# A change to a kernel

A Trainium2 kernel in raw Bass. Each change is traced through the code before it is run; then its result is given, and at the end why.

## The inputs

From the reference program:

~~~python
kernel_name = 'mk_adaln_d1_jaxref_r4_69b49a'
~~~

The reference program's inputs, by name, type and shape:

~~~text
L0_attn_out: float32 [4, 2048, 256]
L0_attn_Ww: float32 [256, 256]
L0_attn_Wr: float32 [256, 256]
L0_attn_decay: float32 [4]
L0_attn_log_alpha: float32 [4]
L0_ffn_w1_w: float32 [1024, 256]
L0_ffn_w1_s: float32 [1024]
L0_ffn_w2_w: float32 [1024, 256]
L0_ffn_w2_s: float32 [1024]
L0_ffn_h1_w: float32 [1024, 1024]
L0_ffn_h1_s: float32 [1024]
L0_ffn_h2_w: float32 [1024, 1024]
L0_ffn_h2_s: float32 [1024]
L0_ffn_w3_w: float32 [256, 1024]
L0_ffn_w3_s: float32 [256]
L0_c: float32 [4, 256]
L0_wmod: float32 [256, 1536]
~~~

## The kernel

This version passes the check below. Parts that the changes do not touch are left out, as marked.

~~~python
from contextlib import ExitStack
import numpy as np
import concourse.bass as bass
from concourse import mybir
F32 = mybir.dt.float32
F32R = mybir.dt.float32r
I32 = mybir.dt.int32
U16 = mybir.dt.uint16
ACT = mybir.ActivationFunctionType
ALU = mybir.AluOpType
AX = mybir.AxisListType
P = 128
B, T, D = 4, 2048, 256
H, DH, C = 4, 64, 64
HID = 1024
KT = D // P
HK = HID // P
NB = B // 2
NP = NB * (H // 2)
STEPS = T // C
TOK = NB * P
HB = C // 2
SB = 8
FS = SB - 1
MASKS = 3
PASS = 12
EPS = 1e-5
# ... lines 28 to 31 left out
BLOCKS = BLK_W3 + HK * KT
SLOT = 8
SLOTS = BLOCKS // SLOT
UNIT_SLOTS = 2
CO_E, CO_DIST, CO_ID = 0, 1, 2
CO_FIRST = CO_ID + P
CO_EYE = CO_FIRST
CO_SUB = CO_EYE + SB
CO_MASK = CO_SUB + HB // SB
CO_BLK = CO_MASK + MASKS * C
CO_UP = CO_BLK + 2
CO_TURN = CO_UP + C
CO_ROW = CO_TURN + P
CO_UNIT = CO_ROW + P
CO_N = CO_UNIT + HB
CHECKS = {0: (0,), 1: (1, 2), 2: (3,), 3: (4, 5, 6, 7), 4: (8, 9), 5: (10,)}
WARM_START, WARM_NORM, WARM_COLS, WARM_LINK, WARM_JUMP = 3, 1, 2, 1, 4
ROUNDS_ACT = {2: (4, 5)} | {3 + k: (6 + k,) for k in range(11)}
ROUNDS_POOL = {0: (0, 2), 1: (1, 3)} | {5 + k: (17 + k,) for k in range(5)}
# ... lines 51 to 68 left out
def half(k):
    return slice(C * k, C * k + C)
def adaln_block(nc, x, wts, wv, wr, wmod, cT, scales, s3, decay, const, out):
    with ExitStack() as ctx:
        def sb(name, shape, dt=F32, c=ctx):
            return c.enter_context(nc.sbuf_tensor(name, [P] + list(shape), dt))
        def sem(name):
            return ctx.enter_context(nc.semaphore(name))
        def sems(name, n):
            return [sem(f"{name}{i}") for i in range(n)]
        main(nc, ctx, sb, sem, sems, x, wts, wv, wr, wmod, cT, scales, s3, decay, const, out)
def main(nc, ctx, sb, sem, sems, x, wts, wv, wr, wmod, cT, scales, s3, decay, const, out):
    pow_dram = nc.dram_tensor("decay_powers", (P, H), F32, kind="Internal").ap()
    duo = [ctx.enter_context(nc.psum_tensor(f"duo{i}", [P, 2, 512], F32)) for i in range(2)]
    solo = [ctx.enter_context(nc.psum_tensor(f"solo{i}", [P, 512], F32)) for i in range(2)]
    mlp = [ctx.enter_context(nc.psum_tensor(f"mlp{i}", [P, 512], F32)) for i in range(2)]
# ... lines 85 to 101 left out
    flag_i = sb("flag_i", [1], I32)
    state = sb("state", [NP, 2, DH])
    rT = [sb(f"rT{i}", [NP, 2, C + 1]) for i in range(2)]
    xin = sb("xin", [NB, D])
# ... lines 106 to 109 left out
    NPAIR = H // 2
    DEC_PAIR, DEC_ALL, DEC_ALPHA = slice(0, NPAIR), slice(NPAIR, NPAIR + H), slice(NPAIR + H, NPAIR + H + NPAIR)
# ... lines 112 to 157 left out
    rg = sb("rg", [NP, 2, C])
    near, cross, far = (sb(k, [2, NP, C]) for k in ("near", "cross", "far"))
    low = sb("low", [2 * NP, SB])
    sub = sb("sub", [2 * NP, SB])
# ... lines 162 to 188 left out
    h_mid, h_ready, sq_ready, ss_ready = sem("h_mid"), sem("h_ready"), sem("sq_ready"), sem("ss_ready")
    ss_floor, rinv_ready, r_ready, gah_ready, base_ready = (sem(k) for k in (
        "ss_floor", "rinv_ready", "r_ready", "gah_ready", "base_ready"))
    hT_full, hT_ready, rT_full, rT_ready = (sem(k) for k in ("hT_full", "hT_ready", "rT_full", "rT_ready"))
    v_full, v_ready, kg_ready = sem("v_full"), sem("v_ready"), sem("kg_ready")
    keys_in, last_in = sem("keys_in"), sem("last_in")
    gram_full, intra_ready, rg_ready = sem("gram_full"), sem("intra_ready"), sem("rg_ready")
    gram_ready, silu_loaded = sems("gram_ready", 2), sem("silu_loaded")
    near_ready, cross_ready, far_ready = sem("near_ready"), sem("cross_ready"), sem("far_ready")
    low_ready, sub_ready, term_ready = sem("low_ready"), sems("sub_ready", FS), sems("term_ready", FS - 1)
    inv_ready, inv_t_ready, inv_moved, diag_ready = sem("inv_ready"), sem("inv_t_ready"), sem("inv_moved"), sem("diag_ready")
    step_full, step_ready, square_turned, square_ready = (sem(k) for k in (
        "step_full", "step_ready", "square_turned", "square_ready"))
    first_full, first_ready, rest_full = sem("first_full"), sem("first_ready"), sem("rest_full")
    mi_full, mi_ready, own_full, own_ready = sem("mi_full"), sem("mi_ready"), sem("own_full"), sem("own_ready")
    pred_full, inter_full, u_ready, vn_full, vn_ready, ds_full, state_ready = (sem(k) for k in (
        "pred_full", "inter_full", "u_ready", "vn_full", "vn_ready", "ds_full", "state_ready"))
    state_decayed = sem("state_decayed")
    o_state_ready, oT_ready, ao_full, ao_scaled, x1_ready = sem("o_state_ready"), sem("oT_ready"), sem("ao_full"), sem("ao_scaled"), sem("x1_ready")
    ln2_stats, ln2_mv, ln2_ve, ln2_rstd, xn2_ready = (sem(k) for k in (
        "ln2_stats", "ln2_mv", "ln2_ve", "ln2_rstd", "xn2_ready"))
    h2T_full, h2_ready, xh_ready, xl_ready = sem("h2T_full"), sem("h2_ready"), sem("xh_ready"), sem("xl_ready")
    l_full, l_act, l_ready = sems("l_full", 3), sems("l_act", 3), sems("l_ready", 3)
    prod_ready, l1_hi = sem("prod_ready"), sem("l1_hi")
    y_full, y_mid, y_ready = sems("y_full", NB), sems("y_mid", NB), sem("y_ready")
    y_out = sem("y_out")
    y_last = sems("y_last", NB)
    w_in = sem("w_in")
    y_half = sems("y_half", NB)
    layers = [(name, m, 0) for name in ("l1", "l2", "l3") for m in range(HK)]
    late = [("l3", m, 0) for m in range(HK)]
    def listed(first, columns, between):
        items = list(first)
        for item in columns:
            items += [item] + between.get(item[:2], [])
        return items
    mixed = listed([("rg", 0, 0), ("start", 0, 1)], late + layers[:2 * HK], {
        ("l3", 0): [("norm2", 0, 0)],
        ("l3", 1): [("values", 0, 1), ("pred", 0, 0), ("gram", 0, 1), ("turn", 0, 0), ("intra", 0, 1), ("u", 0, 0)],
        ("l3", 2): [("fs", 0, 1)],
        ("l3", 3): [("fs", 1, 1)],
        ("l3", 4): [("fs", 2, 1)],
        ("l3", 5): [("ln2", 0, 0), ("fs", 3, 1)],
        ("l3", 6): [("ln2", 1, 0), ("expand", 0, 1)],
        ("l3", 7): [("parts", 0, 0), ("silu", 0, 0), ("y", 0, 0), ("y", 1, 0)],
        ("l1", 7): [("lead", 0, 0), ("far", 0, 1), ("stats", 0, 2)],
        ("l2", 0): [("old", 0, 0), ("norm", 0, 2)],
        ("l2", 1): [("keys", 0, 0)],
        ("l2", 2): [("join", 0, 0), ("square", 0, 2)],
        ("l2", 3): [("length", 0, 2)],
        ("l2", 4): [("n", 3, 1), ("state", 0, 0)],
        ("l2", 5): [("unit", 0, 2)],
        ("l2", 6): [("attn_out", 0, 0), ("residual", 0, 2)],
    })
    alone = [(*item, 0) if len(item) == 2 else item for item in (
        ("check", 0), ("warm", WARM_NORM), ("start", 0), ("warm", WARM_NORM), ("tables", 0), ("start_r", 0), ("masks", 0), ("ready", 0), ("check", 1), ("gram", 0),
        ("heads", 0), ("check", 2), ("values", 0), ("cols", 0), ("warm", WARM_COLS), ("check", 3), ("intra", 0), ("fs", 0), ("fs", 1), ("fs", 2), ("fs", 3), ("expand", 0), ("far", 0),
        ("heads", 1), ("n", 1), ("stats", 0, 1), ("warm", WARM_LINK), ("n", 2), ("cols", 1), ("warm", WARM_LINK), ("n", 3), ("spread", 0),
        ("round", 0), ("round", 1), ("warm", WARM_LINK), ("norm", 0, 1), ("keys", 0), ("wr", 0), ("square", 0, 1), ("length", 0, 1),
        ("solve", 0), ("gates", 0), ("solve", 1), ("start", 0, 1), ("check", 4), ("residual", 0), ("state", 0), ("unit", 0, 1), ("attn_out", 0),
        ("start_r", 0, 1), ("gram", 1, 1), ("check", 5), ("values", 0, 1), ("pred", 0, 1))]
    opening = [(*item, 0) for item in (
        ("norm2", 0), ("turn", 0), ("flag", 0), ("ln2", 0), ("ln2", 1), ("fs", 0), ("flag", 1), ("warm", WARM_JUMP), ("sweep", 1), ("parts", 0), ("intra", 0), ("u", 0),
        ("residual", 0), ("rg", 0), ("round", 2), ("silu", 0))]
    second = listed([], layers[:2 * HK], {
        ("l1", 0): [("sweep", 2, 0)],
        ("l1", 2): [("sweep", 3, 0)],
        ("l1", 4): [("sweep", 4, 0)],
        ("l1", 7): [("sweep", 5, 0), ("sweep", 6, 0), ("expand", 0, 0), ("far", 0, 0)],
        ("l2", 0): [("round", 3, 0), ("n", 1, 0), ("stats", 0, 1)],
        ("l2", 1): [("round", 4, 0), ("n", 2, 0), ("norm", 0, 1)],
        ("l2", 2): [("n", 3, 0), ("round", 5, 0), ("keys", 0, 0), ("square", 0, 1)],
        ("l2", 3): [("solve", 0, 0), ("round", 6, 0), ("length", 0, 1)],
        ("l2", 4): [("old", 0, 0), ("solve", 1, 0), ("round", 7, 0), ("unit", 0, 1)],
        ("l2", 5): [("state", 0, 0), ("round", 8, 0)],
        ("l2", 6): [("round", 9, 0), ("attn_out", 0, 0), ("start", 0, 1), ("rg", 0, 1)],
        ("l2", 7): [("round", 10, 0), ("values", 0, 1), ("norm2", 0, 1), ("gram", 0, 1), ("intra", 0, 1), ("residual", 0, 1)],
    })
    third = listed([], late + layers[:2 * HK], {
        ("l3", 0): [("round", 11, 0), ("fs", 0, 0)],
        ("l3", 1): [("round", 12, 0), ("pred", 0, 0), ("turn", 0, 0), ("u", 0, 0), ("fs", 1, 0)],
        ("l3", 2): [("round", 13, 0), ("fs", 2, 0)],
        ("l3", 3): [("fs", 3, 0)],
        ("l3", 4): [("ln2", 0, 0), ("expand", 0, 0), ("stats", 0, 1)],
        ("l3", 5): [("ln2", 1, 0)],
        ("l3", 6): [("n", 1, 0), ("far", 0, 0), ("norm", 0, 1), ("residual", 0, 1), ("square", 0, 1)],
        ("l3", 7): [("parts", 0, 0), ("silu", 0, 0), ("length", 0, 1), ("n", 2, 0), ("y", 0, 0), ("unit", 0, 1), ("y", 1, 0), ("n", 3, 0)],
        ("l1", 0): [("start", 0, 1)],
        ("l1", 2): [("gram", 0, 1), ("intra", 0, 1)],
        ("l1", 7): [("solve", 0, 0), ("fs", 0, 1), ("fs", 1, 1)],
        ("l2", 0): [("old", 0, 0), ("values", 0, 1), ("keys", 0, 0), ("fs", 2, 1)],
        ("l2", 1): [("solve", 1, 0), ("fs", 3, 1), ("expand", 0, 1), ("stats", 0, 2)],
        ("l2", 2): [("state", 0, 0), ("norm", 0, 2)],
        ("l2", 3): [("far", 0, 1), ("n", 1, 1), ("square", 0, 2)],
        ("l2", 4): [("length", 0, 2), ("attn_out", 0, 0), ("residual", 0, 2)],
        ("l2", 5): [("n", 2, 1), ("unit", 0, 2)],
        ("l2", 7): [("n", 3, 1)],
    })
    def low_halves(words):
        return words.bitcast(U16).rearrange("p (n two) -> p two n", two=2)[:, 0, :]
    def walk(part, n, g, items):
        for name, k, ahead in items:
            a = n + ahead
            if isinstance(n, int):
                if (name, k, ahead) in late or name == "y":
                    happens = 2 <= n <= STEPS + 1
                elif name in ("l1", "l2", "norm2", "turn", "ln2", "parts", "silu"):
                    happens = 1 <= n <= STEPS
                else:
                    happens = a < STEPS
                if not happens:
                    continue
            part(name, k, a, (g + ahead) % 2)
    def of_step(name, k, n):
        return n - 1 if name == "l3" else n
    def begun(n, items):
        if items is mixed:
            return min(n + 2, STEPS) if isinstance(n, int) else n + 2
        return 3 if items is third else n + 1
    def first_step(step):
        step(0, 0, alone)
        step(1, 1, opening)
    def run(eng, step):
        step(1, 1, second)
        step(2, 0, third)
        passes = (STEPS - 5) // PASS
        with nc.Fori(0, passes, engines=(eng.engine,), hint_back_edge=True) as i:
            for j in range(PASS):
                step(PASS * i + 3 + j, (3 + j) % 2, mixed)
        for n in range(3 + PASS * passes, STEPS + 2):
            step(n, n % 2, mixed)
    def after(eng, semaphore, value):
        if not isinstance(value, int) or value > 0:
            eng.wait_ge(semaphore, value)
    def tokens(dram, c, t):
        rows = slice(t * C, (t + 1) * C) if isinstance(t, int) else bass.ds(t * C, C)
        return dram[c::2, rows, :].rearrange("b p d -> p b d")
    def second_one(a):
        return isinstance(a, int) and a == 1
    def x_of(a):
        return y if second_one(a) else xin
    def h_of(a):
        return x1[1] if second_one(a) else h
    def turned_h(a):
        return mlp[0][:] if second_one(a) else duo[0][:, 0, :]
    def turned_r(a):
        return mlp[1][:] if second_one(a) else duo[0][:, 1, :]
    def grams(a, e):
        bank = mlp[e] if second_one(a) else duo[1][:, e, :]
        return bank[:, 0:NP * (C + 1)].rearrange("p (q n) -> p q n", n=C + 1)
    gated = [mlp[0], mlp[1], solo[0]]
    def nth(n, k):
        return HK * n - (HK - 1 - k)
    blocks = [(q, c, e) for q in range(NP) for c, e in ((0, 0), (1, 1), (0, 1), (1, 0))]
    quarters = [(e, q, c, i) for e in range(2) for q in range(NP) for c in range(2) for i in range(2)]
    def quarter(c, i):
        return slice(C * c + HB * i, C * c + HB * i + HB)
    def of_head(ap):
        return ap.rearrange("p (k n) -> p k n", n=HB)
    pair_of = [(b, hp) for b in range(NB) for hp in range(H // 2)]
    UNITS = 3 * HK + 2 * NB
    unit = {key[:2]: u for u, key in enumerate(layers)} | {("y", b): 3 * HK + 2 * b for b in range(NB)}
    def units_done(m, u):
        return UNITS * m - (UNITS - 1 - u)
    def store_last(eng, c):
        for b in range(NB):
            eng.wait_ge(y_last[b], 1)
            eng.dma_start(tokens(out, c, STEPS - 1)[:, b:b + 1, :], y[half(c), b:b + 1, :]).then_inc(y_out, 16)
    with nc.Block() as block:
        @block.sync
        def _(sp):
            def load(parts):
                for dst, blk, count in parts:
                    sp.dma_start(w_full[:, dst:dst + count, :],
                                 wts[blk // SLOT].rearrange("p (b n) -> p b n", n=P)[:, blk % SLOT:blk % SLOT + count, :]).then_inc(w_in, 32 // len(parts))
            def load_layers(m):
                for k in range(HK):
                    if k == 0:
                        after(sp, y_full[NB - 1], m - 1)
# ... lines 368 to 376 left out
            def load_late(m):
                for k in range(HK):
                    if k == 0:
                        sp.wait_ge(l_full[1], nth(m, HK - 1))
                    else:
                        sp.wait_ge(l_full[2], nth(m, k - 1))
                    load([(0, BLK_H2 + HK * k, HK)])
            def load_last(m):
                for k in range(NB):
                    if k == 0:
                        sp.wait_ge(l_full[2], nth(m, HK - 1))
                    else:
                        sp.wait_ge(y_full[k - 1], m)
                    load([(0, BLK_W3, SLOT)])
                    sp.wait_ge(y_half[k], m)
                    load([(0, BLK_W3 + SLOT, SLOT)])
            def program(general):
                run(sp, lambda *args: step(general, *args))
            def keys(p):
                kg_rows = kg[p][:].rearrange("p (b q) e d -> p b (q e d)", b=NB)
                for c in range(2):
                    sp.dma_start(kg_rows[C * c + 1:C * c + C], r[C * c:C * c + C - 1]).then_inc(keys_in, 16)
                    sp.dma_start(kg_rows[C * c:C * c + 1], last[C * c:C * c + 1]).then_inc(keys_in, 16)
            def last_token(n):
                sp.wait_ge(keys_in, 64 * (n + 1))
                for c in range(2):
                    sp.dma_start(last[C * c:C * c + 1], r[C * c + C - 1:C * c + C]).then_inc(last_in, 16)
            def move_inverse(a):
                sp.wait_ge(inv_t_ready, a + 1)
                for c in range(2):
                    sp.dma_start(first_inv_t[half(1 - c)], square_t[half(c)]).then_inc(inv_moved, 16)
            def load_tokens(t):
                for c in range(2):
                    sp.dma_start(xin[half(c)], tokens(x, c, t)).then_inc(x_in, 16)
            def attention(a, p):
                sp.wait_ge(base_ready, a + 1)
                if not isinstance(a, int) or a + 1 < STEPS:
                    load_tokens(a + 1)
                sp.wait_ge(r_ready, a + 1)
                keys(p)
                last_token(a)
            def step(general, n, g, items):
# ... lines 419 to 421 left out
                if whole or 2 <= n <= STEPS + 1:
                    if general:
                        load_late(n - 1)
                        load_last(n - 1)
                    if items is third:
                        attention(n + 1, 1 - g)
                    if items is mixed and (whole or n + 1 < STEPS):
# ... lines 429 to 471 left out
        def _(pool):
            def rsqrt(dst, src, done):
                pool.tensor_tensor(dst[:], src[:], minus_half[:, 0:src.shape[1]], ALU.pow).then_inc(done, 1)
            def stats(a):
                pool.wait_ge(ln1_ve, a + 1)
                rsqrt(rstd1, ve1, ln1_rstd)
            def length(a):
                pool.wait_ge(ss_floor, a + 1)
                rsqrt(rinv, ssm, rinv_ready)
            def masked(dst, mask, e):
                return pool.tensor_tensor(dst[:, e].rearrange("p (b q) n -> p b (q n)", b=NB),
                                          gram[:, e].rearrange("p (b q) n -> p b (q n)", b=NB),
                                          level_mask[:, mask, e].rearrange("p q n -> p (q n)").unsqueeze(1).to_broadcast([P, NB, P]), ALU.mult)
            def step(n, g, items):
                def part(name, k, a, p):
# ... lines 487 to 492 left out
                    if name == "ready":
                        pool.wait_ge(near_tables, 1)
                    if name == "stats":
                        stats(a)
                    if name == "length":
                        length(a)
                    if name == "residual":
                        if items is alone:
                            pool.wait_ge(gates_ready, NB)
# ... lines 502 to 516 left out
                    if name == "gram":
# ... lines 518 to 523 left out
                        ins.then_inc(cross_ready, 1)
                    if name == "l1":
                        pool.wait_ge(l1_hi, nth(n, k))
                        pool.tensor_tensor(act_lo[0][:, k, :], full[k % 3][:], act_hi[0][:, k, :].bitcast(F32), ALU.subtract).then_inc(l_ready[0], 1)
                    if name == "far":
                        if items is alone:
                            pool.wait_ge(inv_ready, now)
                        after(pool, mi_full, a)
                        for e in range(2):
                            ins = masked(far, 2, e)
                        ins.then_inc(far_ready, 1)
                    if (name == "lead" or name == "solve" and k == 0) and items is not alone:
                        pool.wait_ge(inter_full, a)
                        by_head = state[:].rearrange("p (b q) c d -> p b q (c d)", b=NB)
                        pool.tensor_tensor(by_head, by_head, chunk_decay[:].unsqueeze(1).unsqueeze(3).to_broadcast([P, NB, H // 2, 2 * DH]),
                                           ALU.mult).then_inc(state_decayed, 1)
# ... lines 540 to 557 left out
            pool.wait_ge(pool_done, 4)
            stats(0)
            pool.tensor_tensor(chunk_decay[:], gam[:, DEC_PAIR], chunk_decay[:], ALU.pow).then_inc(pool_done, 1)
            length(0)
            pool.wait_ge(pool_done, 5)
            first_step(step)
            run(pool, step)
        @block.scalar
        def _(act):
            def block_diagonal(a):
                act.wait_ge(rest_full, a + 1)
                after(act, own_full, a)
                after(act, mi_full, a)
                for i in range(2):
                    ins = act.activation(diag[:, :, HB * i:HB * (i + 1)], of_head(duo[1][:, 1, 0:2 * NP * HB]), ACT.Copy, scale=con[:, CO_BLK + i:CO_BLK + i + 1])
                ins.then_inc(diag_ready, 1)
            def new_values(a):
                act.wait_ge(vn_full, a + 1)
                act.copy(vn[:].rearrange("p q e n -> p (q e n)"), solo[1][:]).then_inc(vn_ready, 1)
            def step(n, g, items):
                def part(name, k, a, p):
# ... lines 579 to 616 left out
                    if name == "n" and k == 3:
                        block_diagonal(a)
                    if name == "lead" or name == "solve" and k == 0:
                        act.wait_ge(own_full, now)
                        act.copy(vn[:].rearrange("p q e n -> p (q e n)"), solo[1][:]).then_inc(own_ready, 1)
                        act.wait_ge(mi_full, now)
                        act.activation(mi[:].rearrange("p k n -> p (k n)"), duo[0][:, 1, 2 * NP * HB:4 * NP * HB], ACT.Copy, scale=-1.0).then_inc(mi_ready, 1)
                    if name == "old":
                        act.wait_ge(inter_full, a)
                        act.copy(o_state[:].rearrange("p (b q) n -> p b (q n)", b=NB), duo[1][:, :, NP * DH:2 * NP * DH]).then_inc(o_state_ready, 1)
                    if name == "join" or name == "solve" and k == 1:
                        new_values(a)
                    if name == "ln2":
# ... lines 630 to 635 left out
                        ins.then_inc(h2_ready, 1)
                    if name == "silu":
                        after(act, silu_loaded, n - 1)
                        act.activation(unused[:], con[:, CO_E:CO_E + 1], ACT.Silu).then_inc(silu_loaded, 1)
                    if name == "l1":
                        act.wait_ge(l_full[0], nth(n, k))
                        if k >= 2:
# ... lines 643 to 645 left out
                        for j in ([k - 1] if k > 0 else []) + ([k] if k == HK - 1 else []):
                            act.wait_ge(prod_ready, nth(n, j))
                            act.copy(act_hi[0][:, j, :], full[j % 3][:]).then_inc(l1_hi, 1)
                    if name in ("l2", "l3"):
                        layer, m = (1 if name == "l2" else 2), of_step(name, k, n)
                        act.wait_ge(l_full[layer], nth(m, k))
# ... lines 652 to 682 left out
        def _(dve):
            def norm_stats(src, st, mv, ve, count, stats_done, mv_done, ve_done, first=const_in):
                for b in range(NB):
                    ins = dve.bn_stats(st[:, b, :], src[:, b, :])
                ins.then_inc(stats_done, 1)
                dve.wait_ge(first, 16)
                dve.wait_ge(stats_done, count)
                for b in range(NB):
                    ins = dve.bn_aggr(mv[:, b, :], st[:, b, :])
                ins.then_inc(mv_done, 1)
                dve.wait_ge(mv_done, count)
                dve.tensor_scalar(ve[:], mv[:, :, 1], EPS, None, ALU.add).then_inc(ve_done, 1)
            def norm(name, nxt):
                a = nxt - 1
                if name == "stats":
                    if second_one(a):
                        dve.wait_ge(x_next, 32)
                    else:
                        dve.wait_ge(x_in, 32 * nxt - 32 if not isinstance(a, int) or a > 1 else 32)
                    norm_stats(x_of(a), st1, mv1, ve1, nxt, ln1_stats, ln1_mv, ln1_ve, first_in if isinstance(a, int) and a == 0 else const_in)
                if name == "norm":
                    dve.wait_ge(ln1_rstd, nxt)
                    if not second_one(a):
# ... lines 706 to 713 left out
                    ins.then_inc(h_ready, 1)
                if name == "square":
                    dve.wait_ge(h_ready, nxt)
                    after(dve, last_in, 32 * (nxt - 1))
# ... lines 718 to 721 left out
                    dve.tensor_scalar(ssm[:], ss[:], 1e-24, None, ALU.max).then_inc(ss_floor, 1)
                if name == "unit":
                    dve.wait_ge(rinv_ready, nxt)
                    dve.tensor_tensor(r[:].rearrange("p b (h d) -> p (b h) d", h=H), h_of(a)[:].rearrange("p b (h d) -> p (b h) d", h=H),
                                      rinv[:].unsqueeze(2).to_broadcast([P, NB * H, DH]), ALU.mult).then_inc(r_ready, 1)
            def first_part(a):
                dve.wait_ge(first_full, a + 1)
                dve.transpose(square_t[:].rearrange("p k n -> p (k n)"), duo[1][:, 0, 0:2 * NP * HB]).then_inc(square_turned, 1)
                dve.tensor_tensor(first_two[:], first_inv_t, of_head(duo[1][:, 0, 2 * NP * HB:4 * NP * HB]), ALU.subtract).then_inc(first_ready, 1)
                dve.wait_ge(const_in, 16)
                dve.wait_ge(square_turned, a + 1)
                dve.tensor_tensor(square_t[:], square_t[:], con[:, CO_UNIT:CO_UNIT + HB].unsqueeze(1).to_broadcast([P, 2 * NP, HB]),
                                  ALU.add).then_inc(square_ready, 1)
            def step_part(a):
                dve.wait_ge(step_full, a + 1)
                dve.tensor_copy(step_nt[:].rearrange("p k n -> p (k n)"), duo[0][:, 0, 0:2 * NP * HB])
                dve.transpose(step_n.rearrange("p k n -> p (k n)"), duo[0][:, 0, 0:2 * NP * HB]).then_inc(step_ready, 1)
            def step(n, g, items):
                def low_part(layer, k):
                    dve.tensor_tensor(act_lo[layer % 2][:, k, :], full[k % 2][:], act_hi[layer % 2][:, k, :].bitcast(F32),
                                      ALU.subtract).then_inc(l_ready[layer], 1)
                def part(name, k, a, p):
                    now = a + 1
                    if name in ("stats", "norm", "square", "unit"):
                        norm(name, now)
                    if name == "tables":
                        tables()
# ... lines 749 to 780 left out
                    if name == "u":
# ... lines 782 to 784 left out
                        dve.tensor_tensor(by_head, by_head, duo[0][:, :, 0:NP * DH].rearrange("p e (q d) -> p e q d", q=NP), ALU.subtract).then_inc(u_ready, 1)
                    if name == "fs" and k == 0:
                        dve.wait_ge(near_ready, now)
                        dve.tensor_reduce(low[:], near[:].rearrange("p e q (a n) -> p (e q) n a", n=SB), AX.X, ALU.add).then_inc(low_ready, 1)
# ... lines 789 to 791 left out
                        dve.tensor_tensor(sub[:, :, 0:1], con[:, CO_EYE:CO_EYE + 1].unsqueeze(1).to_broadcast([P, 2 * NP, 1]), low[:, :, 0:1],
                                          ALU.subtract).then_inc(sub_ready[0], 1)
                    if name == "sweep" or name == "fs" and k > 0:
                        for j in (k,) if name == "sweep" else (2 * k - 1, 2 * k):
                            dve.wait_ge(const_in, 16)
# ... lines 797 to 801 left out
                            dve.tensor_tensor(sub[:], sub[:], sub_term[:], ALU.subtract).then_inc(sub_ready[j], 1)
                    if name == "expand":
                        dve.wait_ge(sub_ready[FS - 1], now)
                        dve.tensor_tensor(inv[:].rearrange("p k (a n) -> p k a n", n=SB), sub[:].unsqueeze(2).to_broadcast([P, 2 * NP, HB // SB, SB]),
# ... lines 806 to 816 left out
                    if name == "join" and (not isinstance(n, int) or n + 1 < STEPS):
                        first_part(n + 1)
                    if name == "state":
                        by_chunk = "p q (c n) -> p c q n"
                        outputs = duo[0][:, :, 0:NP * C].rearrange("p c (q n) -> p c q n", n=C)
                        change = duo[0][:, :, NP * C:NP * C + NP * DH].rearrange("p c (q d) -> p c q d", d=DH)
                        o, s = o_state[:].rearrange(by_chunk, c=2), state[:].rearrange("p q c d -> p c q d")
                        dve.wait_ge(ds_full, now)
                        if items is alone:
# ... lines 826 to 842 left out
                    if name == "norm2":
# ... lines 844 to 847 left out
                        ins.then_inc(xn2_ready, 1)
                    if name == "parts":
                        dve.wait_ge(h2_ready, KT * n)
                        flat = h2[:].rearrange("p k b n -> p k (b n)")
                        dve.tensor_copy(xh[:], flat).then_inc(xh_ready, 1)
                        dve.wait_ge(xh_ready, n)
                        dve.tensor_tensor(xl[:], flat, xh[:].bitcast(F32), ALU.subtract).then_inc(xl_ready, 1)
                    if name == "l1":
                        dve.wait_ge(l_act[0], nth(n, k))
                        if k >= 3:
                            dve.wait_ge(l_ready[0], nth(n, k - 3))
                        up, s = gated[k % 3][:, TOK:2 * TOK], scale_sb[:, 1, k:k + 1]
                        dve.scalar_tensor_tensor(full[k % 3][:], up, s, gate[k % 2][:], ALU.mult, ALU.mult).then_inc(prod_ready, 1)
                    if name in ("l2", "l3"):
                        layer, m = (1 if name == "l2" else 2), of_step(name, k, n)
                        dve.wait_ge(l_act[layer], nth(m, k))
# ... lines 864 to 877 left out
            def tables():
                dve.wait_ge(pow_full, 1)
                near_pow = solo[0][:, 0:H * C].rearrange("p (n k) -> p k n", k=H)
                for k in range(MASKS):
                    m = con[:, CO_MASK + k * C:CO_MASK + (k + 1) * C]
                    ins = dve.tensor_tensor(level_mask[:, k].rearrange("p e q n -> p (e q) n"), near_pow, m.unsqueeze(1).to_broadcast([P, H, C]), ALU.mult)
                ins.then_inc(near_tables, 1)
            def masks():
                near_pow = solo[0][:, 0:H * C].rearrange("p (n k) -> p k n", k=H)
                up = con[:, CO_UP:CO_UP + C].unsqueeze(1).to_broadcast([P, NPAIR, C])
                for e in range(2):
                    for b in range(NB):
                        dve.tensor_tensor(intra_mask[:, e, b], near_pow[:, e * NPAIR:(e + 1) * NPAIR, :], up, ALU.mult)
                    ins = dve.tensor_copy(tail_decay[:].rearrange("p (q e) -> p e q", e=2)[:, e, :], near_pow[:, e * NPAIR:(e + 1) * NPAIR, C - 1])
                ins.then_inc(tables_ready, 1)
            def heads():
                dve.wait_ge(pow_full, 2)
                for e in range(2):
                    for c in range(2):
                        row_pow = solo[1][half(e), 0:H * C].rearrange("p (n k) -> p k n", k=H)[:, e * NPAIR:(e + 1) * NPAIR, :]
                        ins = dve.tensor_copy(head_decay[half(e), :, c, :], row_pow)
                ins.then_inc(heads_ready, 1)
            def flag(k):
                if k == 0:
                    dve.wait_ge(checked, SLOTS // UNIT_SLOTS)
                    dve.tensor_reduce(any_low[:], slot_low[:], AX.X, ALU.max).then_inc(flag_col, 1)
                if k == 1:
                    dve.wait_ge(flag_row, 1)
                    dve.tensor_reduce(row_low[0:1, :], duo[1][0:1, 1, 0:P], AX.X, ALU.max).then_inc(flag_col, 1)
                    dve.wait_ge(flag_col, 2)
                    dve.tensor_scalar(flag_i[0:1, :], row_low[0:1, :], 0.0, None, ALU.is_gt).then_inc(flag_set, 1)
            def columns():
                dve.wait_ge(col_full, 1)
                for k in range(KT):
                    dve.tensor_copy(sbm[:, k, :], mlp[0][:, B * k:B * k + B])
                    ins = dve.tensor_scalar(cb1[:, k, :], mlp[0][:, B * (KT + k):B * (KT + k + 1)], 1.0, None, ALU.add)
                ins.then_inc(cols_ready, 1)
# ... lines 915 to 932 left out
            dve.reciprocal(gam[:, 0:NPAIR + H], gam[:, 0:NPAIR + H]).then_inc(gamma_ready, 1)
            norm("stats", 1)
            dve.wait_ge(mod_full, 1)
            dve.tensor_copy(sa[:, 0, :], duo[1][:, 0, 0:D])
            dve.tensor_scalar(ca1[:, 0, :], duo[1][:, 0, D:2 * D], 1.0, None, ALU.add).then_inc(shift_ready, 1)
            dve.wait_ge(shift_ready, 2)
            norm("norm", 1)
            norm("square", 1)
            dve.wait_ge(cleared, 1)
            norm("unit", 1)
            first_step(step)
            run(dve, step)
        @block.tensor
        def _(pe):
            def program(general):
                run(pe, lambda *args: step(general, *args))
            def first_term(m, c, to):
                return pe.matmul(of_head(duo[0][half(to), 0, 0:2 * NP * HB])[:, m, :], cross[half(c), m // NP, m % NP, :], inv[half(c), m, :], start=True, stop=True)
            def square_and_term(m, rows):
                return pe.matmul(duo[1][rows, 0, :].rearrange("p (t k n) -> p t k n", t=2, n=HB)[:, :, m, :], step_nt[rows, m, :],
                                 step_and_inv[rows, :, m, :], start=True, stop=True)
            def inner(m, c):
                return pe.matmul(of_head(duo[0][half(c), 1, 2 * NP * HB:4 * NP * HB])[:, m, :], far[half(c), m // NP, m % NP, :],
                                 diag[half(c), m, HB:C], start=True, stop=True)
            def own(p, m, c):
                e, (b, hp) = m // NP, pair_of[m % NP]
                hd = 2 * hp + e
                return pe.matmul(solo[1][half(c), m % NP * P + DH * e:m % NP * P + DH * e + DH], diag[half(c), m, :],
                                 v[p][half(c), b, hd * DH:(hd + 1) * DH], start=m == 0, stop=m == 2 * NP - 1)
            def old_state(b, hp, c, e):
                q, col = b * (H // 2) + hp, NP * DH + (2 * hp + c) * C
                return pe.matmul(duo[1][half(1 - e), b, col:col + C], state[half(e), q, c, :], rg[half(e), q, c, :], start=True, stop=True)
            def corner(m, e, q, c):
                return pe.matmul(solo[1][quarter(c, 1), q * P + DH * e:q * P + DH * e + DH], mi[quarter(c, 0), m, :],
                                 vn[quarter(c, 0), q, e, :], start=False, stop=True, skip_group_check=True)
            def warm(count, bank):
                for _ in range(count):
                    pe.matmul(bank, o_state[:, 0, :], o_state[:].rearrange("p q n -> p (q n)"), start=True, stop=True)
            def step(general, n, g, items):
                def weights_in(m, u):
                    pe.wait_ge(w_in, 32 * units_done(m, u))
                def product(dst, w, parts, is_first, is_last):
                    for i, part in enumerate(parts):
                        general_ops = (w[1], part.bitcast(F32)) if general else (w[0], part)
                        mm = pe.matmul(dst, *general_ops, start=is_first and i == 0, stop=is_last and i == 1)
                    return mm
                def layer(name, k):
                    bank = gated[k % 3] if name == "l1" else mlp[k % 2]
                    m = of_step(name, k, n)
                    if name == "l1":
                        if k == 2:
                            pe.wait_ge(v_ready, begun(n, items))
# ... lines 985 to 994 left out
                        if general:
                            weights_in(n, unit[name, k])
                        for i, w in enumerate((BLK_W1, BLK_W2)):
                            for j in range(KT):
                                mm = product(bank[:, i * TOK:(i + 1) * TOK], (w_hi[:, w + KT * k + j, :], w_full[:, KT * i + j, :]),
                                             (xh[:, j, :], xl[:, j, :]), j == 0, j == KT - 1)
                        mm.then_inc(l_full[0], 1)
                    if name in ("l2", "l3"):
                        i = 1 if name == "l2" else 2
                        hi, lo = act_hi[(i - 1) % 2], act_lo[(i - 1) % 2]
# ... lines 1005 to 1009 left out
                        if general:
                            weights_in(m, unit[name, k])
                        if items is mixed and name == "l2" and k == 2 and (not isinstance(n, int) or n + 1 < STEPS):
                            pe.wait_ge(inv_moved, 32 * n - 64)
# ... lines 1014 to 1025 left out
                def last_layer(k, first_time, js):
# ... lines 1027 to 1029 left out
                    if k == 0 and js[0] == 0:
                        pe.wait_ge(l_act[2], nth(m, HK - 2))
                        if items is third:
                            pe.wait_ge(rounded[1], 9)
                    if k == 1 and js[0] == 0:
                        pe.wait_ge(l_act[2], nth(m, HK - 1))
                    for j in js:
                        if first_time:
                            pe.wait_ge(l_ready[2], nth(m, j))
                        u, first = unit["y", k] + j // (HK // 2), KT * (j % (HK // 2))
                        if general and first == 0:
                            weights_in(m, u)
                        w3 = w_hi[:, BLK_W3 + KT * j:BLK_W3 + KT * (j + 1), :].rearrange("p a n -> p (a n)")
                        w3_full = w_full[:, first:first + KT, :].rearrange("p a n -> p (a n)")
                        for i, part in enumerate((hi, lo)):
                            ops = (part[:, j, rows].bitcast(F32), w3_full) if general else (part[:, j, rows], w3)
                            mm = pe.matmul(mlp[k][:, 0:D], *ops, start=j == 0 and i == 0, stop=j == HK - 1 and i == 1)
                        if general and j == HK // 2 - 1:
                            mm.then_inc(y_half[k], 1)
                    if js[-1] == HK - 1:
                        mm.then_inc(y_full[k], 1)
                def part(name, k, a, p):
                    now = a + 1
                    if name in ("l1", "l2", "l3"):
                        layer(name, k)
                    if name == "y" and general:
                        last_layer(k, k == 0, range(HK))
                    if name == "y" and k == 0 and not general:
                        last_layer(0, True, range(HK - 1))
                    if name == "y" and k == 1 and not general:
                        last_layer(1, False, range(HK // 2))
                        last_layer(0, True, range(HK - 1, HK))
                        last_layer(1, False, range(HK // 2, HK))
                    if name == "cols" and k == 0:
                        pe.wait_ge(spread_done, 2)
                        pe.wait_ge(wmod_in[1], 16)
                        for q, col in enumerate([c * D + kt * P for c in (3, 4, 2, 5) for kt in range(KT)]):
                            for kt in range(KT):
                                mm = pe.matmul(mlp[0][:, B * q:B * q + B], wmod_sb[:, kt, col:col + P], scT[:, kt, :], start=kt == 0, stop=kt == KT - 1)
                        mm.then_inc(col_full, 1)
                    if name == "gates":
                        pe.wait_ge(cols_ready, 1)
                        pe.wait_ge(gates_wide, 1)
                        for b in range(NB):
                            for i in range(2 * KT):
                                mm = pe.transpose(mlp[b][:, i * P:(i + 1) * P], gate_cols[:, i // KT, i % KT, 2 * b:2 * b + 2, :].rearrange("p b n -> p (b n)"), ident)
                            mm.then_inc(gates_spread, 1)
                    if name == "warm":
                        warm(k, duo[1][:, 0, :] if items is opening else duo[0][:, 1, :])
                    if name == "flag" and k == 0:
                        pe.wait_ge(flag_col, 1)
                        pe.transpose(duo[1][0:1, 1, 0:P], any_low[:], ident).then_inc(flag_row, 1)
                    if name == "tables":
                        pe.wait_ge(pow_in, 32)
                        pe.wait_ge(const_in, 16)
                        flat = hank[:].rearrange("p n h -> p (n h)")
                        pe.matmul(solo[0][:, 0:H * C], con[:, CO_TURN:CO_TURN + P], flat, start=True, stop=True).then_inc(pow_full, 1)
                    if name == "heads" and k == 0:
                        flat = hank[:].rearrange("p n h -> p (n h)")
                        pe.matmul(solo[1][:, 0:H * C], con[:, CO_ROW:CO_ROW + P], flat, start=True, stop=True).then_inc(pow_full, 1)
                    if name == "start":
                        pe.wait_ge(h_ready, now)
                        if second_one(a):
                            pe.wait_ge(gates_ready, NB)
                        else:
                            after(pe, state_ready, a if items is second else a - 1)
                        h_a, in_h = h_of(a), turned_h(a)
                        for kt in range(KT):
                            for b in range(NB):
                                mm = pe.transpose(in_h[:, (kt * NB + b) * P:(kt * NB + b + 1) * P], h_a[:, b, kt * P:(kt + 1) * P], ident)
                        mm.then_inc(hT_full, 1)
                    if name == ("start_r" if items is alone else "start"):
                        in_r = turned_r(a)
                        pe.wait_ge(r_ready, now)
                        for q, (b, hp) in enumerate(pair_of):
                            mm = pe.transpose(in_r[:, q * P:(q + 1) * P], r[:, b, hp * P:(hp + 1) * P], ident)
                        mm.then_inc(rT_full, 1)
                    if name == "values":
                        if items is alone:
                            pe.wait_ge(tables_ready, 1)
                            pe.wait_ge(small_in, 5 * 16)
                        pe.wait_ge(hT_ready, now)
                        if items in (second, third):
                            pe.wait_ge(prod_ready, nth(n, HK - 3))
                        if items is mixed:
                            pe.wait_ge(rT_ready, n + 1)
                            pe.wait_ge(prod_ready, nth(n - 1, HK - 3))
                        for b in range(NB):
                            for kt in range(KT):
                                mm = pe.matmul(solo[0][:, b * D:(b + 1) * D], hT[:, kt, b, :], wv_sb[:, kt, :], start=kt == 0, stop=kt == KT - 1)
                        mm.then_inc(v_full, 1)
                    if name == "gram":
                        pe.wait_ge(const_in, 16)
                        pe.wait_ge(rT_ready, now)
                        if second_one(a):
                            pe.wait_ge(hT_ready, now)
                        if items is second:
                            pe.wait_ge(ao_scaled, a)
                        for q, c, e in blocks:
                            mm = pe.matmul(grams(a, e)[half(c), q, :], rT[p][half(e), q, c, 0:C], rT[p][half(e), q, c, :], start=True, stop=True)
                        mm.then_inc(gram_full, 1)
                    if name == "pred":
                        pe.wait_ge(const_in, 16)
                        pe.wait_ge(hT_ready, now if items is alone else begun(n, items))
                        pe.wait_ge(rT_ready, now if items is alone else begun(n, items))
                        if items is alone:
                            pe.wait_ge(state_ready, a)
                        for q, c, e in blocks:
                            mm = pe.matmul(duo[0][half(c), e, q * DH:(q + 1) * DH], rT[p][half(e), q, c, 0:C],
                                           state[half(e), q, c, :], start=True, stop=True)
                        mm.then_inc(pred_full, 1)
                    if name == "n":
                        pe.wait_ge(const_in, 16)
                        if k == 1:
                            pe.wait_ge(cross_ready, now)
                            pe.wait_ge(inv_ready, now)
                            if items is third:
                                pe.wait_ge(state_ready, a)
                        if k == 2:
                            pe.wait_ge(step_ready, now)
                            pe.wait_ge(inv_t_ready, now)
                            if items is third:
                                pe.wait_ge(ao_scaled, a)
                        if k == 3:
                            pe.wait_ge(square_ready, now)
                            pe.wait_ge(first_ready, now)
                        for m in range(2 * NP) if k == 1 else ():
                            for c in range(2):
                                mm = first_term(m, c, c)
                        for e, q, c, i in quarters if k > 1 else ():
                            rows, m = quarter(c, i), e * NP + q
                            if k == 2:
                                mm = square_and_term(m, rows)
                            if k == 3:
                                back = quarter(1 - c if items is mixed else c, i)
                                mm = pe.matmul(of_head(duo[1][back, 1, 0:2 * NP * HB])[:, m, :], square_t[rows, m, :], first_two[rows, m, :], start=True, stop=True)
                        mm.then_inc({1: step_full, 2: first_full, 3: rest_full}[k], 1)
                    if name == "join":
                        has_next = not isinstance(n, int) or n + 1 < STEPS
                        pe.wait_ge(const_in, 16)
                        if has_next:
                            pe.wait_ge(step_ready, n + 2)
                        pe.wait_ge(mi_ready, now)
                        pe.wait_ge(own_ready, now)
                        pe.wait_ge(o_state_ready, a)
                        for e in range(2):
                            for q in range(NP):
                                m = e * NP + q
                                for c in range(2):
                                    last_corner = corner(m, e, q, c)
                                if has_next:
                                    for i in range(2):
                                        for c in range(2):
                                            last_terms = square_and_term(m, quarter(c, i))
                        last_corner.then_inc(vn_full, 1)
                        if has_next:
                            last_terms.then_inc(first_full, 1)
                    if name == "lead" or name == "solve" and k == 0:
                        with_next = name == "lead" and (not isinstance(n, int) or n + 1 < STEPS)
                        pe.wait_ge(const_in, 16)
                        if with_next:
                            pe.wait_ge(cross_ready, n + 2)
                            pe.wait_ge(inv_ready, n + 2)
                        pe.wait_ge(far_ready, now)
                        pe.wait_ge(diag_ready, now)
                        if items is alone:
                            pe.wait_ge(v_ready, now)
                            pe.wait_ge(heads_ready, 1)
                        else:
                            pe.wait_ge(rg_ready, a)
                            pe.wait_ge(u_ready, a)
                        for m in range(2 * NP):
                            for c in range(2):
                                last_own = own(p, m, c)
                            b, hp, chain = m // NP, m // 2 % 2, m % 2
                            for e in range(2) if items is not alone else ():
                                last_old = old_state(b, hp, chain, e)
                        last_own.then_inc(own_full, 1)
                        for m in range(2 * NP):
                            for c in range(2):
                                last_inner = inner(m, c)
                            for c in range(2) if with_next else ():
                                last_first = first_term(m, c, 1 - c)
                        if items is not alone:
# ... lines 1214 to 1216 left out
                        last_inner.then_inc(mi_full, 1)
                    if name == "solve" and k == 1:
                        pe.wait_ge(const_in, 16)
                        pe.wait_ge(mi_ready, now)
# ... lines 1221 to 1224 left out
                        mm.then_inc(vn_full, 1)
                    if name == "state":
                        pe.wait_ge(const_in, 16)
                        pe.wait_ge(kg_ready, now)
# ... lines 1229 to 1253 left out
            def shift(b):
                for k in range(KT):
                    mm = pe.matmul(duo[1][:, b, :], scB[:, k, 2 * b:2 * b + 2, :].rearrange("p b n -> p (b n)"), wmod_sb[:, k, 0:2 * D],
                                   start=k == 0, stop=k == KT - 1)
                mm.then_inc(mod_full, 1)
# ... lines 1259 to 1271 left out
INPUTS = ("x", "wts", "wv", "wr", "wmod", "cT", "scales", "s3", "decay", "const")
def kernel(**inputs):
# ... lines 1274 to 1276 left out
    def turned(w):
        o, i = w.shape
        return w.reshape(o // P, P, i // P, P).transpose(3, 0, 2, 1).reshape(P, -1, P)
# ... lines 1280 to 1298 left out
    aps = [nc.dram_tensor(f"in_{k}", arrays[k].shape, F32, kind="ExternalInput").ap() for k in INPUTS]
    out = nc.dram_tensor("out_y", (B, T, D), F32, kind="ExternalOutput").ap()
# ... lines 1301 to 1304 left out
~~~

## The check

Each version is built for the chip and then run in the instruction-level simulator with its race detector on. The run must end, and the outputs must be finite and agree with the reference within bounds. A version can fail by a data race, a semaphore race, a deadlock, NaN or inf, wrong values, a read of memory that it has not written, or a refusal by the build. The simulator fills memory that was never written with NaN and refuses most reads of bytes that still belong to an earlier tile.

## Change 1, to the kernel above

~~~diff
--- before.py
+++ after.py
@@ -271,15 +271,16 @@
         ("l3", 3): [("fs", 3, 0)],
         ("l3", 4): [("ln2", 0, 0), ("expand", 0, 0), ("stats", 0, 1)],
         ("l3", 5): [("ln2", 1, 0)],
-        ("l3", 6): [("n", 1, 0), ("far", 0, 0), ("norm", 0, 1), ("residual", 0, 1), ("square", 0, 1)],
-        ("l3", 7): [("parts", 0, 0), ("silu", 0, 0), ("length", 0, 1), ("n", 2, 0), ("y", 0, 0), ("unit", 0, 1), ("y", 1, 0), ("n", 3, 0)],
+        ("l3", 6): [("n", 1, 0), ("far", 0, 0), ("norm", 0, 1), ("square", 0, 1)],
+        ("l3", 7): [("parts", 0, 0), ("silu", 0, 0), ("length", 0, 1), ("residual", 0, 1), ("n", 2, 0), ("y", 0, 0), ("unit", 0, 1), ("y", 1, 0)],
         ("l1", 0): [("start", 0, 1)],
+        ("l1", 1): [("n", 3, 0)],
         ("l1", 2): [("gram", 0, 1), ("intra", 0, 1)],
         ("l1", 7): [("solve", 0, 0), ("fs", 0, 1), ("fs", 1, 1)],
         ("l2", 0): [("old", 0, 0), ("values", 0, 1), ("keys", 0, 0), ("fs", 2, 1)],
-        ("l2", 1): [("solve", 1, 0), ("fs", 3, 1), ("expand", 0, 1), ("stats", 0, 2)],
-        ("l2", 2): [("state", 0, 0), ("norm", 0, 2)],
-        ("l2", 3): [("far", 0, 1), ("n", 1, 1), ("square", 0, 2)],
+        ("l2", 1): [("solve", 1, 0), ("fs", 3, 1), ("expand", 0, 1)],
+        ("l2", 2): [("state", 0, 0), ("stats", 0, 2)],
+        ("l2", 3): [("far", 0, 1), ("n", 1, 1), ("norm", 0, 2), ("square", 0, 2)],
         ("l2", 4): [("length", 0, 2), ("attn_out", 0, 0), ("residual", 0, 2)],
         ("l2", 5): [("n", 2, 1), ("unit", 0, 2)],
         ("l2", 7): [("n", 3, 1)],
~~~

### Trace

1. The diff, in order, all in `third` (step 2, so a=2 for ahead 0 and a=3 for ahead 1).
- `("l3", 6)`: drops residual a=3.
- `("l3", 7)`: residual a=3 is placed after length a=3; `("n", 3, 0)` is dropped.
- `("l1", 1)`: new, holds `("n", 3, 0)`. This touches duo[1] bank 1, rest_full, diag and diag_ready, and now follows `("start", 0, 1)`.
- `("l2", 1)`, `("l2", 2)`, `("l2", 3)`: stats a=4 and norm a=4 each move one slot later (st1, mv1, ve1, rstd1, h).

2. Residual: does length block it or need it? Pool length a=3 waits `ss_floor` 4, which DVE square a=3 raises in l3,6. Square waits h_ready and last_in 96. SP issues the last-token copies of step 2 after its keys, and these stem from r_ready 3, an earlier unit. SP then waits base_ready 4 before loading tokens of step 4, which residual a=3 presumably feeds. Nothing printed between length and residual needs that load. The residual body is left out in part; no cycle shows.

3. Stats and norm a=4: stats waits `x_in` 32*5-32 = 128, from the load gated by base_ready 4, now far earlier. Norm waits ln1_rstd 5, and Pool stats a=4 sits in l2,2 behind ve1. Both precede norm in l2,3, and length a=4 in l2,4 follows square. Start a=3, which reads h, is issued in l1,0, and values a=3 waits for hT_ready. The order norm, square is kept. This closes on the printed lines, with norm's inner lines left out.

4. n 3 for a=2 on PE: it waits square_ready 3 and first_ready 3, raised by DVE first_part after first_full 3 from n 2. n 2 remains in l3,7, so the inputs exist. Does start a=3 destroy something still needed? It writes duo[0] banks 0 and 1. Step_part's reads of duo[0] bank 0 end before step_ready 3, which n 2 awaited. The n 3 operands square_t and first_two are in SBUF. So start before n 3 does no damage there.

5. Who reads the n 3 result? ACT block_diagonal: `act.wait_ge(rest_full, a + 1)`, two activations reading `duo[1][:, 1, 0:2 * NP * HB]`. NP=4, HB=32, so columns 0:256 of duo[1] bank 1. It raises diag_ready 3. The printed PE wait for diag_ready 3 is in solve 0, after l1,7.

6. Next writer of that bank: gram a=3 after l1,2. `grams(3, 1)` is duo[1][:, 1, 0:260], the same columns. Its waits under `third` are const_in 16 and rT_ready 4 only; the ao_scaled wait is for `second` and the hT_ready wait for a=1.

7. What ordered them before the change? PE and ACT walk the same list. With n 3 in l3,7, ACT passes block_diagonal before any work at start a=3 or at l1,0 and l1,1. An rT_ready count raised by ACT in start would then cover the diag read. The rT copy itself is among left-out lines.

8. After the change start a=3 comes first. rT_ready 4 depends on rT_full 4, issued in l1,0, with n 3 only two layer units later. Whichever engine makes the copy, it can finish before ACT reaches block_diagonal. In `alone`, `second` and `mixed`, n 3 of one step still precedes the next start.

9. Can l1,2 on PE close the gap? Between n 3 and gram it writes solo[0]. The printed wait is v_ready with begun = 3, met by values a=2 long before. Weight waits in the general program come from SP loads keyed to PE's own l_full and y_full counts. Lines 985 to 994 are left out; an l_act count for an earlier k would still precede block_diagonal on ACT, whose l1,2 activation comes after it. A prod_ready count for k=0 or 1 may not cover it either: ACT's l_act for those units is raised before n 3. No printed line carries diag_ready 3 to gram.

10. Concretely: ACT starts two activations over bank 1 on rest_full 3, while PE runs l1,2's 8 matmuls and then gram's writes into the same bank and partitions. The Trainium skill's PSUM page says a TensorE write and a ScalarE read on one bank and quadrant must be semaphore-guarded. Bank 0 of duo[1] is safe: its reads end before square_ready and first_ready, which n 3 awaits.

11. Cycle check: ACT's start work waits on PE start, which waits on h_ready 4, r_ready 4 and state_ready 2. All stem from earlier slots, so no deadlock appears.

12. Weighing: the residual and stats moves look harmless. The n 3 move is expected to leave block_diagonal's PSUM read unordered with gram's write. A detector should report that before any value is compared. The remaining doubt is the left-out waits.

Verdict before the run: it fails with a data race (chance of passing: 24 in 100).

### Result

The version failed with a data race.

~~~text
PsumBankConflict: PSUM bank conflict (core 0): Activation READ(duo1) and the earlier PE WRITE(duo1) both use PSUM bank 3, partitions 0-31, and nothing orders them: the earlier instruction is PE instruction #980 and engine Activation is only synchronized with PE instructions through #969.
Prior Instruction I-27175 :  PE Matmult out=[dt.float32@duo1_set+512:[[1024, 64], [1, 65]]] in=[dt.float32@rT1_set+33280:[[520, 64], [1, 65]], dt.float32@rT1_set+33280:[[520, 64], [1, 64]]] start_tensor_calc=True stop_tensor_calc=True tile_size=(64, 64) tile_position=(64, 0) 
Current Instruction I-3961 : ACT Activation wait:S[mi_full]>=2 out=[dt.float32@diag_set:[[512, 128], [64, 8], [1, 32]]] in=[dt.float32@duo1_set+512:[[1024, 128], [1, 256]], 0, dt.float32@con_set+334:[[688, 128], [1, 1]], 0] func=ActivationFunctionType.Copy 
~~~

## Trying a fix

Step 10 found this fault. ACT's `mi_full>=2` read is the first activation of `block_diagonal(2)` (`con_set+334` is `CO_BLK`). PE #969 fits the end of `n 3`, #970 to #977 `("l1", 2)`, and #980 the third block of gram a=3. Gram needs `diag_ready` 3; a wait there keeps the move.

~~~diff
--- before.py
+++ after.py
@@ -1127,4 +1127,6 @@
                         if items is second:
                             pe.wait_ge(ao_scaled, a)
+                        if items is third:
+                            pe.wait_ge(diag_ready, a)
                         for q, c, e in blocks:
                             mm = pe.matmul(grams(a, e)[half(c), q, :], rT[p][half(e), q, c, 0:C], rT[p][half(e), q, c, :], start=True, stop=True)
~~~

In `third`, gram runs with a=3 and waits for `diag_ready` 3, raised after both reads of the duo[1] bank. ACT reaches `block_diagonal` before its own `("l1", 2)` and needs only `rest_full` 3 and the older `own_full` and `mi_full` counts, so no cycle appears. The risk is a second fault in left-out lines, from the moved residual or from `start` now preceding `n 3`; no printed line shows one. Chance of passing: 85 in 100.

The patched version passed the check.

The run confirms the cure in the simulator; the patched version was not run on a chip. The wait orders both ACT reads before gram and keeps every moved entry. It orders more than the fault needs: all of gram waits in `third`, including its e=0 blocks, which write the other bank of duo[1]. The pass also shows no second fault from the moved residual, stats and norm entries.

## Why change 1 failed

The deciding rule is from the Trainium skill's PSUM page: accesses by two engines to one bank and quadrant need a semaphore order. Before the change n 3 stood ahead of start, so the copy of rT, ordered behind `block_diagonal`, likely protected the read; that copy is in a left-out line. A chip is exposed too, since gram can replace unread n 3 results, or the accesses can collide.

The trace in hindsight. The verdict before the run was right. Steps 5, 6 and 9 decided it: the ACT read of 0:256, the gram write of 0:260, and no printed wait carrying `diag_ready` 3 to gram. One detail proved false: step 8 puts n 3 two layer units after start, but start follows l1,0 and n 3 follows l1,1, so only one layer unit, l1,1, lies between them. The conclusion does not depend on it. Step 7 guessed that ACT raises `rT_ready`, and step 2 only presumed that residual feeds `base_ready`. Step 9 rested partly on left-out waits, and the first result settles that none of them ordered the pair. The patched version keeps the moved residual, stats and norm entries, so the findings of steps 2 and 3 that these moves are harmless also hold in the simulator.

To carry over. When a producer entry in a shared per-engine schedule moves past another entry, find the next writer of the PSUM bank it fills. Check that some chain of waits still orders this writer after the consumer's read. The chain may be direct or run through later work, but work that followed the read before the move may now come ahead of it.
